# A change to a kernel

A Trainium2 kernel in raw Bass. Each change is traced through the code before it is run; then its result is given, and at the end why.

## The inputs

From the reference program:

~~~python
kernel_name = 'mk_conv_preact_d1_conv_nchw256_r2_0708f7'
_drawn_inputs = setup_inputs
def setup_inputs(seed: int=0):
    np.random.seed(seed)
    _w = jnp.asarray
    def _rec_inputs():
        import jax
        import jax.numpy as jnp
        _gk = jax.random.key(seed)
        x = 7.22e-05 + 1 * jax.random.normal(jax.random.fold_in(_gk, 1), (32, 128, 32, 32), jnp.float32)
        return x
    x = _rec_inputs()
    def _L0_conv_setup():
        import jax, jax.numpy as jnp
        import numpy as np
        EPS = 1e-05
        def _bn(x, gamma, beta, axes, ch_shape):
            mean = jnp.mean(x, axis=axes, keepdims=True)
            var = jnp.var(x, axis=axes, keepdims=True)
            xn = (x - mean) * jax.lax.rsqrt(var + EPS)
            return xn * gamma.reshape(ch_shape) + beta.reshape(ch_shape)
        key = jax.random.key(seed)
        ks = jax.random.split(key, 5)
        b, d, n1, n2 = (32, 128, 32, 32)
        k_dim, h, v = (16, 4, 32)
        n = n1 * n2
        m = n
        std_kv = 1.0 / np.sqrt(d)
        std_q = 1.0 / np.sqrt(d * k_dim)
        return {'x': jax.random.normal(ks[0], (b, d, n1, n2), jnp.float32), 'Wq': jax.random.normal(ks[1], (k_dim * h, d), jnp.float32) * std_q, 'Wk': jax.random.normal(ks[2], (k_dim, d), jnp.float32) * std_kv, 'Wv': jax.random.normal(ks[3], (v, d), jnp.float32) * std_kv, 'E': jax.random.normal(ks[4], (n, m, k_dim), jnp.float32), 'gamma_v': jnp.ones((m,), jnp.float32), 'beta_v': jnp.zeros((m,), jnp.float32), 'gamma_q': jnp.ones((k_dim,), jnp.float32), 'beta_q': jnp.zeros((k_dim,), jnp.float32)}
    _L0_conv_all = _L0_conv_setup()
    _L0_conv_in = {k: v for k, v in _L0_conv_all.items() if k in ('Wq', 'Wk', 'Wv', 'E', 'gamma_v', 'beta_v', 'gamma_q', 'beta_q')}
    del _L0_conv_all
    return {'x': x, 'L0_conv_Wq': _L0_conv_in['Wq'], 'L0_conv_Wk': _L0_conv_in['Wk'], 'L0_conv_Wv': _L0_conv_in['Wv'], 'L0_conv_E': _L0_conv_in['E'], 'L0_conv_gamma_v': _L0_conv_in['gamma_v'], 'L0_conv_beta_v': _L0_conv_in['beta_v'], 'L0_conv_gamma_q': _L0_conv_in['gamma_q'], 'L0_conv_beta_q': _L0_conv_in['beta_q']}
def setup_inputs(seed=0):
    import zlib
    import numpy as np
    out = dict(_drawn_inputs(seed))
    spreads = {'L0_conv_gamma_v': (1.0, 0.2),
     'L0_conv_beta_v': (0.0, 0.1),
     'L0_conv_gamma_q': (1.0, 0.2),
     'L0_conv_beta_q': (0.0, 0.1)}
    factors = {'L0_conv_Wk': 8.0}
    for name, (base, spread) in spreads.items():
        noise = np.random.default_rng([zlib.crc32(name.encode()), seed]).standard_normal(out[name].shape)
        drawn = base * np.exp(spread * noise) if base else spread * noise
        out[name] = jnp.asarray(drawn.astype(out[name].dtype))
    for name, factor in factors.items():
        out[name] = (out[name] * factor).astype(out[name].dtype)
    return out
~~~

## The kernel

This version passes the check below. Parts that the changes do not touch are left out, as marked.

~~~python
import concourse.bass as bass
from concourse import mybir
from contextlib import ExitStack
def lambda_conv_kernel(nc: bass.Bass, x, Wq, Wk, Wv, E, gamma_v, beta_v, gamma_q, beta_q, out):
    f32 = mybir.dt.float32
    f32r = mybir.dt.float32r
    ALU = mybir.AluOpType
    ACT = mybir.ActivationFunctionType
    AX = mybir.AxisListType
    P = 128
    B, C, H, W = x.shape
    D = C
    J = H * W // D
    N = H * W
    KD = Wk.shape[0]
    NH = Wq.shape[0] // KD
    V = Wv.shape[0]
    A = P // V
    G = B // A
    BV = B * V
# ... lines 21 to 23 left out
    TN = P // KD
    TILES = N // TN
    PAIRS = TILES // 2
    HALF = P // 2
    BANK = 512
    MJ = J // 2
    BC = BV // 2
    NP = 7
# ... lines 32 to 42 left out
    QS = 3
# ... lines 44 to 47 left out
    def sb(name, shape, dt=f32, stack=ctx):
        return stack.enter_context(nc.sbuf_tensor(name, shape, dt))
    with ctx:
        same_k = sb("same_k", [P, P])
        row_mask = sb("row_mask", [P, TN])
        fold = sb("fold", [P, KD])
        ones = sb("ones", [P, 1])
# ... lines 55 to 66 left out
        q_stats = sb("q_stats", [P, KD, A, 6])
# ... lines 68 to 73 left out
        q_sum = sb("q_sum", [P, KD, 3])
        q_in = sb("q_in", [P, 2, TN, KD])
        q_sq = sb("q_sq", [P, KD])
        q_out = sb("q_out", [P, 2])
        q_tmp = sb("q_tmp", [P, 4])
        q_scale = sb("q_scale", [P, 1])
# ... lines 80 to 87 stand in the diff
        x_more = sb("x_more", [P, SLOTS - MAIN, J * D], stack=early)
        early.close()
        e_hi = sb("e_hi", [P, NP, MJ, TN, KD], f32r)
        e_lo = sb("e_lo", [P, NP, MJ, TN, KD], f32r)
        early = ExitStack()
        top_level = sb("top_level", [P, J // 2, G, KD], stack=early)
        level = sb("level", [P, J // 2, G, KD], stack=early)
        early.close()
        content = sb("content", [P, BV])
        early = ExitStack()
        bn6 = sb("bn6", [P, SLOTS, 2, 2, 3], stack=early)
        v_stats = sb("v_stats", [P, J, A + 1, 6], stack=early)
        early.close()
        q_blk = sb("q_blk", [P, 2 * QT, BH])
        early = ExitStack()
        ident = sb("ident", [P, P], stack=early)
        group_avg = sb("group_avg", [P, P], stack=early)
        w_rows = sb("w_rows", [PC, D], stack=early)
        w_cols = sb("w_cols", [D, PC], stack=early)
        early.close()
        head = sb("head", [P, BC])
        early = ExitStack()
        keys = sb("keys", [P, J, G, A, KD], stack=early)
        exp_sum = sb("exp_sum", [P, B * KD], stack=early)
        lam_diag = sb("lam_diag", [P, BV], stack=early)
        key_max = sb("key_max", [P, G, KD], stack=early)
        key_top = sb("key_top", [P, 1], stack=early)
# ... lines 115 to 120 stand in the diff
        v_nat = sb("v_nat", [P, J, BV], stack=early)
        inner = ExitStack()
        x_main = sb("x_main", [P, MAIN, J * D], stack=inner)
        x_t = sb("x_t", [D, 2, J * C], stack=inner)
        q_nat = sb("q_nat", [P, QS, J, KD, G, NH], stack=inner)
        inner.close()
        t_raw = sb("t_raw", [P, 3, MJ, BC], stack=early)
        early.close()
# ... lines 129 to 142 stand in the diff
        FIRST_SLOTS = ((0, 1, 2, 3), (4, 5, 6, 0), (1, 2, 3, 4))
        def raw_block(t, half, col):
            return t[:, half * MJ:(half + 1) * MJ, col * BC:(col + 1) * BC]
        def value_raw(i):
            return (raw_block(v_nat, 0, 0), t_raw[:, 1], t_raw[:, 0], raw_block(v_nat, 0, 1),
                    raw_block(v_nat, 1, 0), t_raw[:, 2], raw_block(v_nat, 1, 1))[i]
        def value_lo(i):
            return (raw_block(b_lo, 0, 0), t_lo[:, 1], t_lo[:, 0], raw_block(b_lo, 0, 1),
                    raw_block(b_lo, 1, 0), t_lo[:, 2], raw_block(b_lo, 1, 1))[i]
        def value_hi(i):
            return v_hi[:, V_HI_SLOT[i]]
        def e_block(tile, half):
            return e_nat[:, tile * TN:(tile + 1) * TN, half * MJ * KD:(half + 1) * MJ * KD
                         ].rearrange("p n (j k) -> p j n k", j=MJ)
# ... lines 157 to 173 left out
        def sem(name):
            return ctx.enter_context(nc.semaphore(name))
# ... lines 176 to 195 left out
        q_stats_done = sem("q_stats_done")
        q_stored = [sem(f"q_stored{i}") for i in range(QS)]
# ... lines 198 to 206 left out
        exp_summed = sem("exp_summed")
        v_var_ready = sem("v_var_ready")
        v_rstd_ready = sem("v_rstd_ready")
        v_affine = sem("v_affine")
        v_normed = sem("v_normed")
        v_normed_act = sem("v_normed_act")
        t_ready = sem("t_ready")
        v_hi_first = sem("v_hi_first")
        v_hi_ready = sem("v_hi_ready")
# ... lines 216 to 222 stand in the diff
        lam_zeroed = sem("lam_zeroed")
        lam_masked = sem("lam_masked")
        lam_spread = sem("lam_spread")
        content_ready = sem("content_ready")
        q_moments = sem("q_moments")
# ... lines 228 to 234 left out
        e_lo_ready = sem("e_lo_ready")
# ... lines 236 to 240 left out
        res_loaded = sem("res_loaded")
# ... lines 242 to 250 left out
        def _(sp):
            def load_x(b, i):
                sp.dma_start(x_in(i), x_v[:, bass.ds(b, 1), :]).then_inc(x_loaded[i], 16)
            def held(value):
                return value if isinstance(value, int) else sp.snap(value)
            def load_e(p, tile):
                n = held(p * (2 * TN) + tile * TN)
                sp.dma_start(e_nat[:, tile * TN:(tile + 1) * TN], e_v[:, bass.ds(n, TN), :]).then_inc(e_loaded[tile], 16)
            def next_e(p):
                sp.wait_ge(e_lo_ready, p * NP + NP - 1)
                load_e(p + 1, 1)
                sp.wait_ge(e_lo_ready, p * NP + NP)
                load_e(p + 1, 0)
# ... lines 264 to 266 left out
            def load_res(grp, half):
                at = held(grp * GN)
                for a in range(A):
                    sp.dma_start(res[a * V:(a + 1) * V, :, half, :],
                                 x_q[:, a * G * NH:(a + 1) * G * NH, bass.ds(at, GN)]).then_inc(res_loaded, 16)
            def store_res(grp, half, begin=0, end=GN, rows=range(G * NH)):
                at = held(grp * GN + begin)
                for a in range(A):
                    sp.dma_start(out_q[:, a * G * NH + rows.start:a * G * NH + rows.stop, bass.ds(at, end - begin)],
                                 res[a * V:(a + 1) * V, rows.start:rows.stop, half, begin:end]).then_inc(res_stored, 16)
            def store_q(a):
                sp.wait_ge(proj_read, 8 * a + 8)
                sp.dma_start(q_dram[:, a], q_nat[:, a % QS].rearrange("p j k g h -> p (j k) (g h)")
                             ).then_inc(q_stored[a % QS], 16)
            for i in range(GB // 2):
                load_x(i, i)
            sp.dma_start(w_rows[0:QC, :], Wq).then_inc(weights_loaded, 16)
            sp.dma_start(w_rows[QC:QC + KC, :], Wk).then_inc(weights_loaded, 16)
            sp.dma_start(w_rows[QC + KC:PC, :], Wv).then_inc(weights_loaded, 16)
            for i in range(GB // 2, SLOTS):
                load_x(i, i)
            sp.dma_start(gam_v[:, :], gamma_v.rearrange("(p j) -> p j", j=J)).then_inc(params_loaded, 16)
            sp.dma_start(bet_v[:, :], beta_v.rearrange("(p j) -> p j", j=J)).then_inc(params_loaded, 16)
            for n in range(TN):
                sp.dma_start(gam_q[n * KD:(n + 1) * KD, :], gamma_q.rearrange("(k a) -> k a", a=1)).then_inc(params_loaded, 16)
                sp.dma_start(bet_q[n * KD:(n + 1) * KD, :], beta_q.rearrange("(k a) -> k a", a=1)).then_inc(params_loaded, 16)
            for b in range(B - SLOTS):
                sp.wait_ge(x_transposed, b + 1)
                load_x(b + SLOTS, b % SLOTS)
                if b % G == 2 and b > G:
                    store_q(b // G - 1)
            load_e(0, 0)
            load_e(0, 1)
            store_q(A - 2)
            store_q(A - 1)
            next_e(0)
            for i in range(QS):
                sp.wait_ge(q_stored[i], 16 * len(range(i, A, QS)))
# ... lines 305 to 311 stand in the diff
            next_e(2)
            sp.wait_ge(q_diag_ready, 2)
            load_q(2, 0)
            sp.wait_ge(res_added, 2)
            store_res(0, 0)
            def even_loads(p, grp, half):
                next_e(p)
                sp.wait_ge(res_added, p)
                store_res(grp - 1, 1 - half)
            def odd_loads(p, grp, half, queries=True):
                next_e(p)
                sp.wait_ge(res_stored, grp * (16 * A))
                load_res(grp + 1, 1 - half)
                if queries:
                    sp.wait_ge(q_diag_ready, p + 1)
                    load_q(grp + 2, half)
            odd_loads(3, 1, 1)
            sp.wait_ge(queried, PPB)
            with sp.Fori(1, BLOCKS - 1) as blk:
                for half in range(2):
                    even_loads(blk * PPB + 2 * half, blk * 2 + half, half)
                    odd_loads(blk * PPB + 2 * half + 1, blk * 2 + half, half)
# ... lines 334 to 336 left out
            sp.wait_ge(res_added, PAIRS - 1)
            store_res(GROUPS - 1, 1, 0, 2 * TN)
            sp.wait_ge(res_added, PAIRS)
            store_res(GROUPS - 1, 1, 2 * TN, GN, range(0, G * NH // 2))
            sp.wait_ge(res_added, PAIRS + 1)
            store_res(GROUPS - 1, 1, 2 * TN, GN, range(G * NH // 2, G * NH))
            sp.wait_ge(res_stored, (GROUPS + 2) * 16 * A)
        @block.gpsimd
        def _(pool):
            steps = [0]
            def link(ins):
                steps[0] += 1
                ins.then_inc(pool_step, 1)
                pool.wait_ge(pool_step, steps[0])
            pool.memset(ident[:], 0.0).then_inc(memsets, 1)
            pool.memset(group_avg[:], 1.0 / (4 * GN_C)).then_inc(memsets, 1)
            pool.memset(row_mask[:], 1.0).then_inc(memsets, 1)
            pool.memset(ones[:], 1.0).then_inc(consts, 1)
# ... lines 355 to 362 left out
            pool.affine_select(out=row_mask[:], in_=row_mask[:], compare_op=ALU.is_ge, fill=0.0, base=0,
                               pattern=[[-KD, TN]], channel_multiplier=1).then_inc(memsets, 1)
# ... lines 365 to 367 left out
            pool.affine_select(out=row_mask[:], in_=row_mask[:], compare_op=ALU.is_ge, fill=0.0, base=KD - 1,
                               pattern=[[KD, TN]], channel_multiplier=-1).then_inc(consts, 1)
            pool.memset(ones_sq[:], 1.0).then_inc(ones_ready, 1)
            pool.memset(lam_diag[:], 0.0).then_inc(lam_zeroed, 1)
            def norm_images(k):
# ... lines 373 to 378 left out
                ins = pool.tensor_tensor(gn_bias[:, sl], gn_out[:, sl, 1], gn_rstd[:, sl], ALU.mult)
# ... lines 380 to 383 left out
                for i in range(sl.start, sl.stop):
                    xi = x_in(i)
                    pool.tensor_scalar(xi, xi, gn_rstd[:, i:i + 1], gn_bias[:, i:i + 1],
                                       ALU.mult, ALU.add).then_inc(x_normed, 1)
            def shift_keys(a):
                pool.wait_ge(key_spread_ready, a + 1)
                pool.tensor_tensor(keys[:, :, :, a], keys[:, :, :, a], key_spread[:].unsqueeze(1).to_broadcast([P, J, G, KD]),
                                   ALU.subtract).then_inc(keys_shifted, 1)
            def sum_keys(a):
                pool.wait_ge(keys_exp, a + 1)
                if a > 0:
                    pool.wait_ge(exp_summed, a)
# ... lines 396 to 398 left out
                pool.tensor_tensor(of_a, level[:, 0], level[:, 1], ALU.add).then_inc(exp_summed, 1)
            def values_rstd(part):
                js = slice(V_PARTS[part].start, V_PARTS[part].stop)
                pool.wait_ge(v_var_ready, part + 1)
                pool.tensor_tensor(v_rstd[:, js], v_var[:, js], minus_half[:, js], ALU.pow).then_inc(v_rstd_ready, 1)
            def first_lo(n):
                pool.wait_ge(e_hi_ready, n + 1 if n < 3 else NP)
                pool.tensor_tensor(e_lo[:, FIRST_SLOTS[0][n]], first_block(n), e_hi[:, FIRST_SLOTS[0][n]].bitcast(f32),
                                   ALU.subtract).then_inc(e_lo_ready, 1 if n < 3 else 4)
# ... lines 408 to 410 left out
            def e_sums(p, first=False):
                pool.wait_ge(e_loaded[1], p * 16 + 16)
                if not first:
                    pool.wait_ge(e_lo_ready, p * NP - NP + 3)
# ... lines 415 to 417 left out
                pool.tensor_tensor(s_buf[:, 1], s_buf[:, 0], e_block(0, 0), ALU.subtract).then_inc(s_ready, 1)
                a21 = e_block(1, 0)
                pool.tensor_tensor(a21, e_block(0, 0), a21, ALU.subtract).then_inc(s_ready, 1)
            def e_last_sum(p):
                pool.wait_ge(e_lo_ready, p * NP + 5)
                pool.wait_ge(s_ready, p * 4 - 4 * PLAIN + 2)
                a12 = e_block(0, 1)
                pool.tensor_tensor(a12, a12, s_buf[:, 1], ALU.subtract).then_inc(s_ready, 1)
# ... lines 426 to 458 left out
        def _(act):
# ... lines 460 to 476 left out
            def exp_keys(a):
                act.wait_ge(keys_shifted, a + 1)
                nc.scalar.activation(keys[:, :, :, a], keys[:, :, :, a], ACT.Exp).then_inc(keys_exp, 1)
            def first_hi(p, n):
# ... lines 481 to 484 left out
                if (p, n) in ((2, 1), (2, 2)):
                    act.wait_ge(first_summed, 4)
# ... lines 487 to 490 left out
            def split_hi(p, i):
# ... lines 492 to 497 left out
                if isinstance(p, int) and p == PLAIN:
                    if i in (1, 2):
                        act.wait_ge(half_done, 3)
                    else:
                        act.wait_ge(first_summed, 12 if i in (3, 4) else 8)
# ... lines 503 to 505 left out
            def first_values_hi(c):
                nc.scalar.activation(v_hi[:, c, 0], v_nat[:, 0, c * BC:(c + 1) * BC], ACT.Identity, bias=v_shift[:, 0:1],
                                     scale=v_scale[:, 0:1]).then_inc(v_hi_first if c == 0 else v_hi_ready, 1)
            def values_hi(j):
                s = (0, 4)[j // MJ]
                nc.scalar.activation(v_hi[:, s:s + 2, j % MJ], v_nat[:, j].rearrange("p (c v) -> p c v", c=2), ACT.Identity,
                                     bias=v_shift[:, j:j + 1], scale=v_scale[:, j:j + 1]).then_inc(v_hi_ready, 1)
            def normalise(j):
                act.wait_ge(v_hi_ready, j + 1)
                nc.scalar.activation(v_nat[:, j], v_nat[:, j], ACT.Identity, bias=v_shift[:, j:j + 1],
                                     scale=v_scale[:, j:j + 1]).then_inc(v_normed_act, 1)
            def t_hi(i, n):
                act.wait_ge(t_ready, n)
                nc.scalar.activation(value_hi(i), value_raw(i), ACT.Copy).then_inc(t_hi_ready, 1)
# ... lines 520 to 526 left out
            for a in range(A):
                if a >= QS:
                    act.wait_ge(q_stored[a % QS], 16 * (a // QS))
                    act.wait_ge(q_stats_done, a - QS + 1)
                for i in range(G):
# ... lines 532 to 539 left out
                    elif a > 0:
                        read_proj(8 * a - 1, a - 1, G - 1, (a - 1) % QS)
# ... lines 542 to 547 left out
            read_proj(B - 1, A - 1, G - 1, (A - 1) % QS)
            exp_keys(2)
            act.wait_ge(v_affine, 1)
            first_values_hi(0)
            first_values_hi(1)
            values_hi(1)
# ... lines 554 to 569 stand in the diff
            nc.scalar.activation(content[:], ps_b[:, 1], ACT.Copy).then_inc(content_ready, 1)
            def norm_queries(p, i, part):
                if part.start == 0:
                    if i % 2 == 0:
                        act.wait_ge(q_blk_loaded[i // 2], (p // PPB) * 16 + 16)
                    if i % 2 == 0 and not (isinstance(p, int) and p == 0):
# ... lines 576 to 578 left out
                for n in part:
                    ins = nc.scalar.activation(to[:, n], of, ACT.Identity, bias=q_shift_n[:, n:n + 1], scale=q_scale_n[:, n:n + 1])
                if part.stop == TN:
# ... lines 582 to 594 left out
            act.wait_ge(q_stored[0], 32)
            act.wait_ge(q_stats_done, A)
            t_hi(1, 2)
            t_hi(2, 2)
            first_hi(2, 3)
            act.wait_ge(q_affine, 1)
            norm_queries(0, 0, ALL)
# ... lines 602 to 609 stand in the diff
            for i in range(PLAIN, PPB):
                pair(i, i, False)
            with act.Fori(1, BLOCKS - 1) as blk:
                for i in range(PPB):
                    pair(blk * PPB + i, i, False)
# ... lines 615 to 617 left out
        def _(dve):
            steps = [0]
            def link(ins):
                steps[0] += 1
                ins.then_inc(dve_step, 1)
                dve.wait_ge(dve_step, steps[0])
            dve.wait_ge(consts, 6)
            link(nc.vector.tensor_reduce(fold[:], ident[:].rearrange("p (m k) -> p k m", k=KD), AX.X, ALU.add))
            nc.vector.tensor_copy(same_k[:].rearrange("p (m k) -> p m k", k=KD),
                                  fold[:].unsqueeze(1).to_broadcast([P, TN, KD])).then_inc(same_k_ready, 1)
            def gn_moments(k, part=None, halves=range(2)):
                b, count = BATCHES[k]
                part = part or range(count)
# ... lines 631 to 642 left out
                nc.vector.tensor_scalar(sets[:, :, 2], sets[:, :, 2], 4.0 / (J * D), EPS, ALU.mult, ALU.add).then_inc(gn_stats, 1)
# ... lines 644 to 653 left out
            def some_query_stats(a, ks):
                dve.wait_ge(proj_read, 8 * a + 8)
                for k in ks:
                    ins = nc.vector.bn_stats(q_stats[:, k, a], q_nat[:, a % QS, :, k].rearrange("p j g h -> p j (g h)"))
                return ins
            def split_lo(p, i):
                dve.wait_ge(e_hi_ready, p * NP + i + 1)
                nc.vector.tensor_tensor(e_lo[:, i], e_source(i), e_hi[:, i].bitcast(f32),
                                        ALU.subtract).then_inc(e_lo_ready, 1)
            def first_lo(p, n):
                if (p, n) == (1, 0):
                    dve.wait_ge(e_lo_ready, NP)
                dve.wait_ge(e_hi_ready, p * NP + (n + 1 if n < 3 else NP))
                nc.vector.tensor_tensor(e_lo[:, FIRST_SLOTS[p][n]], first_block(n), e_hi[:, FIRST_SLOTS[p][n]].bitcast(f32),
                                        ALU.subtract).then_inc(e_lo_ready, 1 if n < 3 else 4)
            def value_split_lo(i):
                nc.vector.tensor_tensor(value_lo(i), value_raw(i), value_hi(i).bitcast(f32),
                                        ALU.subtract).then_inc(v_lo_ready, 1)
            def t_split_lo(i, n):
                dve.wait_ge(t_hi_ready, n)
                nc.vector.tensor_tensor(value_lo(i), value_raw(i), value_hi(i).bitcast(f32),
                                        ALU.subtract).then_inc(t_lo_ready, 1)
# ... lines 676 to 682 left out
            def keys_top(a):
# ... lines 684 to 687 left out
                nc.vector.tensor_scalar(key_diag[:], ident[:], key_top[:], None, ALU.mult).then_inc(key_diag_ready, 1)
# ... lines 689 to 729 left out
            some_query_stats(0, range(14, KD)).then_inc(q_stats_done, 1)
# ... lines 731 to 742 left out
            some_query_stats(1, range(10, KD)).then_inc(q_stats_done, 1)
# ... lines 744 to 748 left out
            def evacuate_head(p, odd):
                dve.wait_ge(product_done, p * NP - PLAIN * NP + 1)
                ins = nc.vector.tensor_tensor(head[:], BANK_OF[odd][0], content[:, 0:BC], ALU.add)
                if odd:
                    for t in range(2):
                        ins = nc.vector.tensor_tensor(pos[:, odd, t, BC:BV], bank_d, content[:, BC:BV], ALU.add)
# ... lines 755 to 782 left out
            def evacuate_first(p):
                for n, (bank, t, col) in enumerate(BANKS[n] for n in FINISH[p]):
                    cols = (left, right)[col]
                    dve.wait_ge(first_summed, p * 4 + n + 1)
                    if n == 0 and p > 1:
                        dve.wait_ge(queried, p - 1)
                    nc.vector.tensor_tensor(pos[:, p % 2, t, cols], bank, content[:, cols], ALU.add
                                            ).then_inc(evacuated, 4 if n == 0 else 1)
            def add_out(p):
                if p % 2 == 0:
                    dve.wait_ge(res_loaded, (p // 2 + 1) * (16 * A))
                dve.wait_ge(queried, p + 1)
                r = res[:, :, (p // 2) % 2, (p % 2) * 2 * TN:(p % 2 + 1) * 2 * TN].rearrange("v f (t n) -> v f t n", t=2)
                s = ps_b[:, 0, 0:BANK].rearrange("v (t f n) -> v f t n", t=2, n=TN)
                nc.vector.tensor_tensor(r, s, r, ALU.add).then_inc(res_added, 1)
            def add_group(p, half):
                dve.wait_ge(res_loaded, p * (8 * A) + 16 * A)
                dve.wait_ge(queried, p + 2)
                r = res[:, :, half].rearrange("v f (t n) -> v f t n", t=4)
                s = ps_b[:, 0].rearrange("v (t f n) -> v f t n", t=4, n=TN)
                nc.vector.tensor_tensor(r, s, r, ALU.add).then_inc(res_added, 2)
            def add_half(p, half):
                dve.wait_ge(queried, p + 1 + half)
                rows = slice(half * G * NH // 2, (half + 1) * G * NH // 2)
                r = res[:, :, (p // 2) % 2, (p % 2) * 2 * TN:(p % 2 + 1) * 2 * TN].rearrange("v f (t n) -> v f t n", t=2)
                s = ps_b[:, 0, half * BANK:(half + 1) * BANK].rearrange("v (t f n) -> v f t n", t=2, n=TN)
# ... lines 809 to 828 stand in the diff
                link(nc.vector.tensor_tensor(sets[:, :, :, 0], sets[:, :, :, 1], sets[:, :, :, 1], ALU.mult))
                link(nc.vector.tensor_reduce(q_sum[:], sets.rearrange("p k n s -> p k s n"), AX.X, ALU.add))
                link(nc.vector.scalar_tensor_tensor(q_sq[:], q_sum[:, :, 2], 1.0 / (G * J * NH // 2), q_sum[:, :, 0], ALU.mult, ALU.add))
                nc.vector.tensor_copy(q_in[:, 0], q_sum[:, :, 1].unsqueeze(1).to_broadcast([P, TN, KD]))
                nc.vector.tensor_copy(q_in[:, 1], q_sq[:].unsqueeze(1).to_broadcast([P, TN, KD])).then_inc(q_moments, 1)
            def query_affine():
                dve.wait_ge(q_averaged, 1)
                link(nc.vector.tensor_copy(q_out[:], q_ps))
                link(nc.vector.tensor_tensor(q_tmp[:, 2:3], q_out[:, 0:1], q_out[:, 0:1], ALU.mult))
                link(nc.vector.tensor_tensor(q_tmp[:, 0:1], q_out[:, 1:2], q_tmp[:, 2:3], ALU.subtract))
                nc.vector.tensor_scalar(q_tmp[:, 0:1], q_tmp[:, 0:1], EPS, None, ALU.add).then_inc(q_var_ready, 1)
                dve.wait_ge(q_rstd_ready, 1)
                link(nc.vector.tensor_tensor(q_scale[:], q_tmp[:, 1:2], gam_q[:], ALU.mult))
                link(nc.vector.tensor_tensor(q_tmp[:, 3:4], q_out[:, 0:1], q_scale[:], ALU.mult))
                link(nc.vector.tensor_tensor(q_shift[:], bet_q[:], q_tmp[:, 3:4], ALU.subtract))
                nc.vector.tensor_scalar(q_scale_n[:], row_mask[:], q_scale[:], None, ALU.mult)
                nc.vector.tensor_scalar(q_shift_n[:], row_mask[:], q_shift[:], None, ALU.mult).then_inc(q_affine, 1)
            value_stats(A - 1, A - 1, range(G - 2))
            def affine(part):
                js = slice(V_PARTS[part].start, V_PARTS[part].stop)
                dve.wait_ge(params_loaded, 16 * (2 + 2 * TN))
                dve.wait_ge(v_rstd_ready, part + 1)
                link(nc.vector.tensor_tensor(v_scale[:, js], v_rstd[:, js], gam_v[:, js], ALU.mult))
                link(nc.vector.tensor_tensor(v_tmp[:, js], v_mv[:, js, 0], v_scale[:, js], ALU.mult))
                nc.vector.tensor_tensor(v_shift[:, js], bet_v[:, js], v_tmp[:, js], ALU.subtract).then_inc(v_affine, 1)
            for part, js in enumerate(V_PARTS):
# ... lines 855 to 859 left out
                link(ins)
# ... lines 861 to 863 left out
            def normalise(j):
                dve.wait_ge(v_affine, 1)
                dve.wait_ge(v_hi_ready, j + 1)
                nc.vector.tensor_scalar(v_nat[:, j], v_nat[:, j], v_scale[:, j:j + 1], v_shift[:, j:j + 1],
                                        ALU.mult, ALU.add).then_inc(v_normed, 1)
            keys_max(A - 1)
            normalise(0)
            keys_top(A - 1)
            normalise(1)
            dve.wait_ge(key_top_spread, A)
            dve.wait_ge(keys_shifted, A - 1)
            nc.vector.tensor_tensor(keys[:, :, :, A - 1], keys[:, :, :, A - 1],
# ... lines 876 to 882 stand in the diff
            dve.wait_ge(q_stored[2], 16)
            dve.wait_ge(q_stats_done, A - 1)
# ... lines 885 to 914 stand in the diff
            evacuate_first(1)
            add_out(0)
            for n in range(3):
                split_lo(PLAIN, n)
            add_out(1)
            t_split_lo(3, 3)
            t_split_lo(5, 4)
            evacuate_first(2)
# ... lines 923 to 975 left out
        def _(pe):
# ... lines 977 to 1027 left out
            for a in range(A):
                for i in range(G):
# ... lines 1030 to 1039 left out
                        turn_key_max(TURNED_AT[b], b - 1)
                    if b in SPREAD_AT:
                        pe.wait_ge(key_spread_ready, SPREAD_AT[b] + 1)
                    if b not in (0, 2):
                        project(b - 1, (i - 1) % G)
                    if b in AVERAGE_AT:
# ... lines 1046 to 1070 stand in the diff
                pe.wait_ge(lam_masked, G)
                for s in range(B // TN):
                    cols = slice(s * TN * V, (s + 1) * TN * V)
                    ins = nc.tensor.matmul(ps_b[:, 1, cols], same_k[:], lam_diag[:, cols], start=True, stop=True)
                ins.then_inc(lam_spread, 1)
            def average_queries():
                pe.wait_ge(q_moments, 1)
                pe.wait_ge(lam_masked, G)
                pe.wait_ge(content_ready, 1)
                for s in range(2):
                    ins = nc.tensor.matmul(q_ps[:, s:s + 1], q_in[:, s].rearrange("p n k -> p (n k)"), inv_p[:],
# ... lines 1082 to 1084 left out
            def plain_sums(p, j, passes, last=False, only=None):
                half, slots_of = j // MJ, FIRST_SLOTS[p]
                order = FINISH[p] if j == J - 1 or p == 0 else FINISH[p - 1]
                for at, (bank, tile, col) in enumerate(BANKS[n] for n in order):
                    if only is not None and at not in only:
                        continue
# ... lines 1091 to 1096 stand in the diff
                    if p > 0 and j == 0:
                        pe.wait_ge(evacuated, p * NP - NP + (4, 5, 6, 7)[at])
                    for n, (e, v) in enumerate(((e_hi, hi), (e_lo, hi), (e_hi, lo))):
                        if n in passes:
                            ins = nc.tensor.matmul(bank, e[:, slot, j % MJ].rearrange("p n k -> p (n k)"), v,
                                                   start=(j == 0 and n == 0), stop=(j == J - 1 and n == 2),
                                                   skip_group_check=True)
                    if last:
                        ins.then_inc(first_summed, 1)
                return ins
            def product(p, odd, i, first=False, js=range(MJ)):
                pe.wait_ge(e_lo_ready, p * NP + i + 1)
# ... lines 1109 to 1111 left out
                hi, lo = value_hi(i), value_lo(i)
                for j in js:
                    for n, (e, v) in enumerate(((e_hi, hi), (e_lo, hi), (e_hi, lo))):
# ... lines 1115 to 1119 left out
            def query_images(odd, bank, groups=range(G)):
                for t in range(2):
                    for g in groups:
                        for a in range(A):
                            cols = slice((g * A + a) * V, (g * A + a + 1) * V)
                            to = bank * BANK + (t * G + g) * V
                            ins = nc.tensor.matmul(ps_b[a * V:(a + 1) * V, 0, to:to + V], pos[:, odd, t, cols],
                                                   q_diag[:, odd, t, (a * G + g) * V:(a * G + g + 1) * V], start=True, stop=True)
# ... lines 1128 to 1140 left out
                    product(p + 2, 0, 1)
                query_images(1, 1).then_inc(queried, 2)
            def query_half(p, half):
                pe.wait_ge(evacuated, p * NP + NP - 1 + half)
                pe.wait_ge(q_diag_ready, p + 1)
# ... lines 1146 to 1168 stand in the diff
                ins = plain_sums(0, j, (2,))
            ins.then_inc(half_done, 1)
            spread_content()
            for at in range(4):
                pe.wait_ge(v_lo_ready, (3, 3, 4, 4)[at])
                for j in range(MJ, J):
                    plain_sums(0, j, (2,), last=(j == J - 1), only=(at,))
            def plain_pair(p):
                pe.wait_ge(e_lo_ready, p * NP + 2)
                for j in range(MJ):
                    ins = plain_sums(p, j, (0, 1, 2))
                    if p == 1 and j == MJ - 2:
# ... lines 1181 to 1186 stand in the diff
                    plain_sums(p, j, (0, 1, 2))
                if p == 1:
                    query(0, first=True)
                plain_sums(p, J - 1, (0, 1, 2), last=True)
            plain_pair(1)
# ... lines 1192 to 1233 left out
~~~

## The check

Each version is built for the chip and then run in the instruction-level simulator with its race detector on. The run must end, and the outputs must be finite and agree with the reference within bounds. A version can fail by a data race, a semaphore race, a deadlock, NaN or inf, wrong values, a read of memory that it has not written, or a refusal by the build. The simulator fills memory that was never written with NaN and refuses most reads of bytes that still belong to an earlier tile. The race detector takes semaphore waits and drains, with what follows from them, as order. Queue order serves between TensorE's matmuls and transposes, except in the row-tile case below; on another engine it does not order a compute instruction's write after an earlier compute instruction's read, whatever the distance. It also counts as data races, when nothing orders them, two engines on one PSUM bank and 32-partition quadrant, reads included; two matmuls from different row tiles of one tiling mode into one bank and quadrant; and two Pool instructions in which different Q7 cores both read or both write the same 16 partitions, the cores being counted from each operand's start partition. A wait on an engine's compute instruction covers its earlier compute instructions. Most reads of SBUF or PSUM bytes last written under another tensor's name are refused, padding included.

## Change 1, to the kernel above

~~~diff
--- before.py
+++ after.py
@@ -80,8 +80,7 @@
         q_shift = sb("q_shift", [P, 1])
         q_scale_n = sb("q_scale_n", [P, TN])
         q_shift_n = sb("q_shift_n", [P, TN])
-        inv_sum = sb("inv_sum", [P, B // TN])
-        inv_mask = sb("inv_mask", [P, B // TN, A])
+        inv_sum = sb("inv_sum", [P, G])
         e_nat = sb("e_nat", [P, 2 * TN, J * KD])
         s_buf = sb("s_buf", [P, 2, MJ, TN, KD])
         early = ExitStack()
@@ -115,6 +114,9 @@
         key_diag = sb("key_diag", [P, P], stack=early)
         key_spread = sb("key_spread", [P, G, KD], stack=early)
         early.close()
+        early = ExitStack()
+        first_b21_lo = sb("first_b21_lo", [P, MJ, BC], f32r, stack=early)
+        early.close()
         res = sb("res", [P, G * NH, 2, GN])
         q_diag = sb("q_diag", [P, 2, 2, B * NH * TN])
         early = ExitStack()
@@ -129,14 +131,19 @@
         b_lo = sb("b_lo", [P, J, BV], f32r)
         t_lo = sb("t_lo", [P, 3, MJ, BC], f32r)
         v_hi = sb("v_hi", [P, NP, MJ, BC], f32r)
+        early = ExitStack()
+        skipped = sb("skipped", [P, 2, BV], stack=early)
+        first_b22_lo = sb("first_b22_lo", [P, MJ, BC], f32r, stack=early)
+        early.close()
         pos = sb("pos", [P, 2, 2, BV])
         ps_a = ctx.enter_context(nc.psum_tensor("ps_a", [P, 2, BV], f32))
         ps_b = ctx.enter_context(nc.psum_tensor("ps_b", [P, 2, BV], f32))
         q_dram = nc.dram_tensor("q_dram", (C, A, J * KD, G * NH), f32).ap()
         bank_a, bank_b, bank_c = ps_a[:, 0, 0:BANK], ps_a[:, 0, BANK:BV], ps_a[:, 1, 0:BANK]
         bank_d = ps_a[:, 1, BANK:BV]
-        sum_ps, q_ps = ps_b[:, 0, P:P + B // TN], ps_b[:, 0, 0:2]
+        sum_ps, q_ps = ps_b[:, 0, P:P + G], ps_b[:, 0, 0:2]
         gn_ps = ps_b[:, 1, 0:GB * 12]
+        lam_ps = ps_b[:, 0, BANK:BANK + G * V]
         turned_ps, spread_ps = ps_b[:, 0, 0:P], ps_b[:, 0, P:2 * P]
         V_HI_SLOT = [0, 2, 3, 1, 4, 6, 5]
         B12_HI_SLOT, B12_LO_SLOT = 1, 6
@@ -216,7 +223,7 @@
         v_lo_ready = sem("v_lo_ready")
         t_hi_ready = sem("t_hi_ready")
         t_lo_ready = sem("t_lo_ready")
-        lam_half = sem("lam_half")
+        lam_part = sem("lam_part")
         half_done = sem("half_done")
         first_summed = sem("first_summed")
         lam_summed = sem("lam_summed")
@@ -305,7 +312,7 @@
             sp.wait_ge(v_var_ready, 2)
             load_q(0, 0)
             load_q(1, 1)
-            sp.wait_ge(lam_summed, 1)
+            sp.wait_ge(first_summed, 8)
             load_res(0, 0)
             load_res(1, 1)
             next_e(1)
@@ -554,16 +561,15 @@
             act.wait_ge(v_affine, 2)
             values_hi(2)
             values_hi(3)
+            act.wait_ge(q_stored[1], 16)
+            act.wait_ge(q_stats_done, 2)
+            values_hi(4)
             normalise(3)
             normalise(2)
             exp_keys(3)
-            act.wait_ge(q_stored[1], 16)
-            act.wait_ge(q_stats_done, 2)
-            values_hi(4)
             for j in range(5, J):
                 values_hi(j)
                 normalise(j - 1)
-            normalise(J - 1)
             for n in range(4):
                 first_hi(1, n)
             act.wait_ge(lam_spread, 1)
@@ -602,8 +608,8 @@
             norm_queries(1, 1, ALL)
             for n in range(3):
                 split_hi(PLAIN, n)
-            t_hi(3, 4)
-            t_hi(5, 3)
+            t_hi(3, 3)
+            t_hi(5, 4)
             norm_queries(2, 2, ALL)
             for n in range(3, NP - 1):
                 split_hi(PLAIN, n)
@@ -809,20 +815,17 @@
                 nc.vector.tensor_tensor(r[:, rows], s[:, rows], r[:, rows], ALU.add).then_inc(res_added, 1)
             def lam_scale():
                 dve.wait_ge(lam_summed, 1)
-                link(nc.vector.reciprocal(inv_sum[:], sum_ps))
-                masks = row_mask[:].rearrange("p (h a) -> p h a", a=A)
-                for half in range(2):
-                    rows = slice(half * HALF, (half + 1) * HALF)
-                    ins = nc.vector.tensor_tensor(inv_mask[rows], inv_sum[rows].unsqueeze(2).to_broadcast([HALF, B // TN, A]),
-                                                  masks[rows, half].unsqueeze(1).to_broadcast([HALF, B // TN, A]), ALU.mult)
+                for a in range(A):
+                    rows = slice(a * V, a * V + KD)
+                    ins = nc.vector.reciprocal(inv_sum[rows], sum_ps[rows])
                 link(ins)
                 dve.wait_ge(lam_zeroed, 1)
-                for half in range(2):
-                    rows = slice(half * HALF, (half + 1) * HALF)
-                    nc.vector.tensor_tensor(
-                        lam_diag[rows].rearrange("p (s h a v) -> p h s a v", h=2, a=A, v=V)[:, half],
-                        ps_b[rows].rearrange("p i (s f) -> p (i s) f", s=2)[:, :, 0:P].rearrange("p s (a v) -> p s a v", v=V),
-                        inv_mask[rows].unsqueeze(3).to_broadcast([HALF, B // TN, A, V]), ALU.mult).then_inc(lam_masked, G // 2)
+                for a in range(A):
+                    rows = slice(a * V, a * V + KD)
+                    nc.vector.tensor_tensor(lam_diag[rows].rearrange("p (g a v) -> p a g v", a=A, v=V)[:, a],
+                                            lam_ps[rows].rearrange("p (g v) -> p g v", v=V),
+                                            inv_sum[rows].unsqueeze(2).to_broadcast([KD, G, V]), ALU.mult
+                                            ).then_inc(lam_masked, G // A)
             def query_moments():
                 dve.wait_ge(q_stats_done, A)
                 sets = q_stats[:].rearrange("p k a (e s) -> p k (a e) s", s=3)
@@ -876,7 +879,6 @@
                                     spread_ps.rearrange("p (g k) -> p g k", k=KD).unsqueeze(1).to_broadcast([P, J, G, KD]),
                                     ALU.subtract).then_inc(keys_shifted, 1)
             some_query_stats(2, range(12, KD)).then_inc(q_stats_done, 1)
-            some_query_stats(A - 1, range(0, 4))
             dve.wait_ge(v_normed, 2)
             dve.wait_ge(v_normed_act, 2)
             nc.vector.tensor_tensor(t_raw[:, 0], raw_block(v_nat, 0, 1), raw_block(v_nat, 0, 0), ALU.subtract).then_inc(t_ready, 1)
@@ -885,30 +887,39 @@
             nc.vector.tensor_tensor(v_hi[:, B12_LO_SLOT], raw_block(v_nat, 0, 1), v_hi[:, B12_HI_SLOT].bitcast(f32),
                                     ALU.subtract).then_inc(v_lo_ready, 1)
             dve.wait_ge(t_ready, 1)
-            dve.wait_ge(lam_half, 1)
+            dve.wait_ge(lam_part, 2)
             nc.vector.tensor_tensor(raw_block(b_lo, 0, 0), raw_block(v_nat, 0, 0), v_hi[:, 0].bitcast(f32),
                                     ALU.subtract).then_inc(v_lo_ready, 1)
-            dve.wait_ge(v_normed_act, J - 2)
+            dve.wait_ge(v_affine, 2)
+            normalise(J - 1)
+            some_query_stats(A - 1, range(0, 6))
+            dve.wait_ge(v_normed, 3)
+            dve.wait_ge(v_normed_act, J - 3)
+            dve.wait_ge(lam_part, 4)
+            dve.wait_ge(exp_summed, A)
+            nc.vector.tensor_tensor(first_b21_lo[:], raw_block(v_nat, 1, 0), value_hi(4).bitcast(f32),
+                                    ALU.subtract).then_inc(v_lo_ready, 1)
+            lam_scale()
+            nc.vector.tensor_tensor(first_b22_lo[:], raw_block(v_nat, 1, 1), value_hi(6).bitcast(f32),
+                                    ALU.subtract).then_inc(v_lo_ready, 1)
+            for n in range(4):
+                first_lo(1, n)
             nc.vector.tensor_tensor(t_raw[:, 1], raw_block(v_nat, 1, 1), t_raw[:, 0], ALU.subtract).then_inc(t_ready, 1)
-            dve.wait_ge(t_ready, 2)
-            nc.vector.tensor_tensor(t_raw[:, 2], raw_block(v_nat, 1, 0), t_raw[:, 1], ALU.subtract).then_inc(t_ready, 1)
+            dve.wait_ge(content_ready, 1)
+            evacuate_first(0)
             dve.wait_ge(v_lo_ready, 1)
             b12 = raw_block(v_nat, 0, 1)
             nc.vector.tensor_tensor(b12, raw_block(v_nat, 1, 1), b12, ALU.subtract).then_inc(t_ready, 1)
-            dve.wait_ge(t_ready, 4)
-            dve.wait_ge(lam_half, 2)
-            value_split_lo(4)
-            lam_scale()
+            dve.wait_ge(t_ready, 3)
             value_split_lo(6)
-            for n in range(4):
-                first_lo(1, n)
-            dve.wait_ge(content_ready, 1)
-            evacuate_first(0)
-            some_query_stats(A - 1, range(4, KD)).then_inc(q_stats_done, 1)
+            some_query_stats(A - 1, range(6, KD)).then_inc(q_stats_done, 1)
             query_moments()
             for n in range(3):
                 first_lo(2, n)
+            nc.vector.tensor_tensor(t_raw[:, 2], raw_block(v_nat, 1, 0), t_raw[:, 1], ALU.subtract).then_inc(t_ready, 1)
+            dve.wait_ge(t_ready, 4)
             query_affine()
+            value_split_lo(4)
             t_split_lo(1, 1)
             t_split_lo(2, 2)
             first_lo(2, 3)
@@ -1046,25 +1057,27 @@
                         gn_average(AVERAGE_AT[b], b - 1)
             project(B - 1, G - 1)
             warm(30)
-            def lambda_half(half):
-                if half == 0:
+            def lambda_part(part):
+                if part == 0:
                     pe.wait_ge(keys_exp, A)
-                for j in range(half * MJ, half * MJ + MJ):
-                    if j < 2:
-                        pe.wait_ge(v_normed, j + 1)
-                    else:
-                        pe.wait_ge(v_normed_act, 2 if j < MJ else j - 1)
-                    for s in range(B // TN):
-                        for h in range(2):
-                            g = 2 * s + h
-                            ins = nc.tensor.matmul(ps_b[h * HALF:(h + 1) * HALF, s // 2, (s % 2) * BANK:(s % 2) * BANK + P],
-                                                   keys[:, j, g].rearrange("p a k -> p (a k)"), v_nat[:, j, g * P:(g + 1) * P],
-                                                   start=(j == 0), stop=(j == J - 1))
-                ins.then_inc(lam_half, 1)
+                    pe.wait_ge(v_normed, 2)
+                else:
+                    pe.wait_ge(v_normed_act, (0, 2, 4, 5)[part])
+                if part == A - 1:
+                    pe.wait_ge(v_normed, 3)
+                for j in (2 * part, 2 * part + 1):
+                    for g in range(G):
+                        for a in range(A):
+                            ins = nc.tensor.matmul(lam_ps[a * V:a * V + KD, g * V:(g + 1) * V], keys[:, j, g, a],
+                                                   v_nat[:, j, (g * A + a) * V:(g * A + a + 1) * V],
+                                                   start=(j == 0 and g == 0), stop=(j == J - 1), skip_group_check=True)
+                ins.then_inc(lam_part, 1)
             def sum_lambdas():
                 pe.wait_ge(exp_summed, A)
-                for s in range(B // TN):
-                    ins = nc.tensor.matmul(sum_ps[:, s:s + 1], exp_sum[:, s * P:(s + 1) * P], ones[:], start=True, stop=True)
+                for g in range(G):
+                    for a in range(A):
+                        ins = nc.tensor.matmul(sum_ps[a * V:a * V + KD, g:g + 1],
+                                               exp_sum[:, (g * A + a) * KD:(g * A + a + 1) * KD], ones[:], start=True, stop=True)
                 ins.then_inc(lam_summed, 1)
             def spread_content():
                 pe.wait_ge(same_k_ready, 1)
@@ -1091,6 +1104,8 @@
                     hi = v_hi[:, (0, 4)[half] + col, j % MJ]
                     if j < MJ and col == 1:
                         lo = v_hi[:, B12_LO_SLOT, j]
+                    elif j >= MJ and p < 2 - col:
+                        lo = (first_b21_lo, first_b22_lo)[col][:, j % MJ]
                     else:
                         lo = b_lo[:, j, col * BC:(col + 1) * BC]
                     slot = slots_of[2 * half + tile]
@@ -1146,23 +1161,20 @@
                 pe.wait_ge(res_added, p)
                 query_images(p % 2, half, range(half * G // 2, (half + 1) * G // 2)).then_inc(queried, 1)
             pe.wait_ge(e_lo_ready, 2)
-            for j in range(MJ):
+            for j in range(J):
                 if j == 0:
                     pe.wait_ge(v_hi_first, 1)
                     plain_sums(0, j, (0, 1), only=(0, 1))
+                if j == MJ:
+                    pe.wait_ge(e_lo_ready, NP)
                 pe.wait_ge(v_hi_ready, j + 1)
                 plain_sums(0, j, (0, 1), only=(2, 3) if j == 0 else None)
-                if j == 0:
+                if j == 1:
                     turn_key_max(A - 1, B)
-                if j == 1:
+                if j == 2:
                     spread_key_top(A - 1)
-            lambda_half(0)
-            pe.wait_ge(e_lo_ready, NP)
-            for j in range(MJ, J):
-                pe.wait_ge(v_hi_ready, j + 1)
-                plain_sums(0, j, (0, 1))
-                if j == MJ + 1:
-                    lambda_half(1)
+                if j >= MJ:
+                    lambda_part(j - MJ)
             sum_lambdas()
             pe.wait_ge(v_lo_ready, 2)
             for j in range(MJ):
@@ -1181,6 +1193,7 @@
                         average_queries()
                 ins.then_inc(half_done, 1)
                 pe.wait_ge(e_lo_ready, p * NP + NP)
+                pe.wait_ge(v_lo_ready, (0, 5, 6)[p])
                 if p == 2:
                     query(1)
                 for j in range(MJ, J - 1):
~~~

### Trace

1. Hunks in order.
 - `inv_sum` becomes [128,8]; `inv_mask` goes.
 - `first_b21_lo` (8 KiB) sits in a closed stack before `res`. `skipped` and `first_b22_lo` (8 KiB each) sit in one before `pos`.
 - `sum_ps` is 8 columns; `lam_ps` is `ps_b[:, 0, 512:768]`.
 - `lam_half` becomes `lam_part`.
 - SP: `wait_ge(lam_summed, 1)` before `load_res(0, 0)` becomes `wait_ge(first_summed, 8)`.
 - ACT: `values_hi(4)` moves up with its two waits, `normalise(J - 1)` goes, and the `t_hi` counts swap.
 - DVE: new `lam_scale`; the tail is reordered around `first_lo(1)`, `evacuate_first(0)`, `query_moments`, `first_lo(2)` and `query_affine`.
 - PE: `lambda_part`, `sum_lambdas`, a new `lo` choice, a `v_lo_ready` wait in `plain_pair`, and a merged j loop.

2. Buffers. `keys` is 8·8·4·16 floats, 16 KiB, then `exp_sum` 2 KiB and `lam_diag` 4 KiB. `first_b21_lo` covers the first 8 KiB of `keys`. Its write follows `wait_ge(lam_part, 4)` (all PE key reads) and `wait_ge(exp_summed, A)` (Pool reads). `res` is 32·2·GN floats; `add_out` slices halves of 2·TN, so GN = 32 and `res` is 8 KiB, exactly over `first_b21_lo`. `first_b22_lo` covers `pos[:, 1]`; it is read for p = 0 only, and `evacuate_first(1)` waits `first_summed` 5. Growth is nil.

3. PSUM accumulation. Is `start=(j == 0 and g == 0)` enough for eight column groups? Each a has its own quadrant (start partition 0, 32, 64, 96; 16 rows). The Trainium skill's PSUM page states that a first matmul clears the bits of its bank and quadrant, and that later ones overwrite where bits are clear. At j = 0, g = 1..7 find clear columns and overwrite; j = 1..7 add. `turned_ps` and `spread_ps` lie in another bank. The sums are sound.

4. `lam_scale`. Rows a·32..a·32+15 of `sum_ps` and `lam_ps` are written by PE before `lam_summed`. `link(ins)` orders the last reciprocal and those before it. `lam_diag` elsewhere is zero from the Pool memset, behind `lam_zeroed`. `same_k` adds partitions equal modulo 16, and row a·32+k keeps k. `lam_masked` receives 4·2 = 8 = G.

5. Value counts. ACT `normalise` runs for j = 3, 2, 4, 5, 6: five increments. `lambda_part` 1 needs 2, part 2 needs 4, part 3 needs 5 and `v_normed` 3 for j = 7 on DVE. DVE's `wait_ge(v_normed_act, J - 3)` is 5. `v_lo_ready` goes 1 (B12 low), 2, 3 (b21), 4 (b22), 5 (`value_split_lo(6)`), 6 (`value_split_lo(4)`), matching (3,3,4,4) and (0,5,6). `t_ready` goes 1, 2, 3 (b12), 4 (t_raw 2), which `t_hi(3, 3)` and `t_hi(5, 4)` match.

6. Early cycle check. DVE waits `lam_part` 2 before b_lo(0,0). PE reaches part 1 at j = 5, needing `v_hi_ready` 6; ACT's `values_hi(5)` follows `exp_keys(3)`, which needs `keys_shifted` 4 from DVE after `key_top_spread`, given by PE at j = 2. DVE did that before this wait. This chain closes.

7. The moved SP wait. `first_summed` gains 4 for p = 0, and the next four only from `plain_sums(p, J - 1, (0, 1, 2), last=True)` inside `plain_pair(1)`. So 8 means the last sums of pair 1 are finished, which does protect `first_b21_lo` from `load_res(0, 0)`. But what lies behind the wait on SP? The program goes `wait_ge(first_summed, 8)`, two `load_res`, `next_e(1)`. `next_e(1)` issues `load_e(2, 1)` and `load_e(2, 0)`, the only loads of E pair 2.

8. Does anything before the eighth increment need pair 2? On PE, `plain_pair(1)` runs `query(0, first=True)` before its `last=True` sums. The body of `query` is left out, but `query_images` reads `q_diag[:, 0]`, and `query_half` shows the wait `q_diag_ready, p + 1`. That data comes from ACT `norm_queries(0, 0, ALL)`, which stands after `act.wait_ge(q_affine, 1)` and also after `first_hi(2, 3)`.

9. `q_affine` is raised at the end of DVE `query_affine()`. In the new DVE order this comes after `for n in range(3): first_lo(2, n)`. `first_lo(2, 0)` waits `e_hi_ready` ≥ 2·7+1 = 15. Pairs 0 and 1 supply 14, so the fifteenth comes from ACT `first_hi(2, 0)`, which splits pair 2 of `e_nat`. The waits of `first_hi` are left out; `e_sums` shows the convention `e_loaded ≥ p * 16 + 16`, so pair 2 needs 48, given only by `load_e(2, ...)`.

10. The ring:
 - SP holds `load_e(2, ...)` until `first_summed` 8.
 - PE holds that until `query(0)` has `q_diag`.
 - ACT holds `q_diag` until `first_hi(2, 3)` and `q_affine`.
 - DVE holds `q_affine` until `first_lo(2, 0..2)`.
 - These need pair 2, which SP holds.

 Could another load break it? `next_e(0)` loads pair 1 only, and `next_e(2)` is later on SP. Could `first_summed` reach 8 elsewhere? In the printed code p = 0 has exactly four `last` increments, and PE issues in order. The old wait, `lam_summed` 1, lay before all of this, so the ring is new.

11. Remaining places. `load_q(0, 0)` and `load_q(1, 1)` precede the SP wait, so queries are not what blocks. `average_queries` in `plain_pair(1)` needs `q_moments`, given by DVE before `first_lo(2)`; it passes. `evacuate_first(0)` needs `content_ready`, whose chain ends before the ring. No earlier failure shows in the printed lines.

12. Weighing. The lambda rewrite and the aliases hold. The moved SP wait closes a four-engine ring on every schedule, with only the hidden waits of `query` and `first_hi` inferred from their data needs. The forecast is a hang with SP at `first_summed` 8, PE in `query(0)` and DVE at `e_hi_ready` 15.

Verdict before the run: it deadlocks (chance of passing: 4 in 100).

### Result

The version deadlocked.

~~~text
DeadlockException: Deadlock detected!
simulate(): machine quiescent with 45 timeline(s) still parked — deadlock:
  core 0 I-1110: parked on SemWait { wait: SyncWait { sync_type: semaphore, id: 169, ant_name: Some("e_loaded0"), wait_mode: sem_ge_imm, wait_value: Some(48), wait_reg: None }, receive_overhead_ns: 4 }
  core 0 I-146: parked on SemWait { wait: SyncWait { sync_type: semaphore, id: 158, ant_name: Some("first_summed"), wait_mode: sem_ge_imm, wait_value: Some(8), wait_reg: None }, receive_overhead_ns: 0 }
  core 0 I-2013: parked on SemWait { wait: SyncWait { sync_type: semaphore, id: 172, ant_name: Some("e_hi_ready"), wait_mode: sem_ge_imm, wait_value: Some(15), wait_reg: None }, receive_overhead_ns: 7 }
  core 0 I-3945: parked on SemWait { wait: SyncWait { sync_type: semaphore, id: 178, ant_name: Some("q_diag_ready"), wait_mode: sem_ge_imm, wait_value: Some(1), wait_reg: None }, receive_overhead_ns: 29 }
[cut]
~~~

## Trying a fix

Steps 7 to 10 found it. The message shows `first_summed` 8, `e_loaded0` 48, `e_hi_ready` 15 and `q_diag_ready` 1. The last sums of `plain_pair(1)` still read `first_b21_lo`, so `wait_ge(first_summed, 8)` is kept as the guard of both `load_res` calls; only `next_e(1)` is moved ahead of it.

~~~diff
--- before.py
+++ after.py
@@ -313,8 +313,8 @@
             load_q(0, 0)
             load_q(1, 1)
+            next_e(1)
             sp.wait_ge(first_summed, 8)
             load_res(0, 0)
             load_res(1, 1)
-            next_e(1)
             next_e(2)
             sp.wait_ge(q_diag_ready, 2)
~~~

`next_e(1)` waits for `e_lo_ready` 13 and 14, which DVE reaches in `first_lo(1)` before pair 2 is needed. The loads then feed `first_hi(2)`, the queries and the eighth `first_summed`. `add_out(0)`, the first printed user of `res`, follows `evacuate_first(1)`, which needs that count anyway. The semaphore totals and buffer guards stay. The remaining risk is a race or wrong value in the reordered DVE tail that the deadlock hid; the printed aliases and counts make it modest. Chance of passing: 86 in 100.

The patched version failed with a semaphore race.

~~~text
SemaphoreRace: DVE (I-2053) waits for semaphore $180 res_loaded >= 64, which can be met by SP (I-150) (incremented it to 16), SP (I-151) (incremented it to 32), SP (I-152) (incremented it to 48), SP (I-153) (incremented it to 64) and also by SP (I-154) (incremented it to 80), SP (I-155) (incremented it to 96), SP (I-156) (incremented it to 112), SP (I-157) (incremented it to 128): on hardware the wait may pass after either.
~~~

### A second try, on top of the first

The deadlock is gone, but the first patch fell short: its new order exposes a race. The DVE wait for `res_loaded` 64 is `add_out(0)`, with p = 0. `load_res(0, 0)` raises the count in four steps to 64; `load_res(1, 1)` follows without a wait and raises it to 128. A DMA's packets are spread over engines that nothing orders, so increments of the second group may fill the first group's count. Before the patch, `next_e(1)` stood behind both groups, and the pair 2 splits ahead of `add_out(0)` waited for its loads, which likely ordered all eight increments before the DVE wait. Moving `next_e(1)` back behind both groups would bring the deadlock back. The second group must therefore start after the first group's count, so SP has to wait for 16 * A between the calls.

~~~diff
--- before.py
+++ after.py
@@ -316,4 +316,5 @@
             sp.wait_ge(first_summed, 8)
             load_res(0, 0)
+            sp.wait_ge(res_loaded, 16 * A)
             load_res(1, 1)
             next_e(2)
~~~

The increments to 80 through 128 now come after the four that the DVE wait counts, so they cannot stand in for them. The SP wait needs only the DMAs just issued, so it adds no ring, and totals stay. `load_res(2, 0)` comes after `store_res(0, 0)` has finished, and pair 3's E loads, issued after `load_res(1, 1)`, likely order the 128 count before it. A hidden race at that count or a wrong value later remains the risk. Chance of passing: 86 in 100.

The patched version passed the check.

The run confirms that both faults are gone under the check; the patched version was not run on a chip. The patch cures and keeps the change, but gives up the overlap of the first two residual loads. "SP has to wait" is too strong: a DVE wait for 128 in `add_out(0)`, in place of the wait for 64, would also count both groups. The try calls it only likely that pair 3's loads order the 128 count; this rests partly on left-out lines.

## Why change 1 failed

The rule of the first fault: an in-order queue holds back everything behind a wait, so that wait must not need work queued behind it. Before the change SP waited for `lam_summed`, which is raised before pair 1 and needs nothing of E pair 2. The first patch keeps the later wait for the residual loads, which write over `first_b21_lo`, and takes only the E loads out from behind it.

The rule of the second fault: an increment that a wait does not count is safe when it is ordered after the wait, or after the increments that the wait counted. The SP wait between the two groups supplies the latter. The original order, with both residual groups ahead of the pair 2 loads, passed without it, likely because those loads had to finish before `add_out(0)`.

A chip would hang too: the code's waits form the cycle, and the debugging page of the Trainium skill lists unsatisfiable waits as a hang.

The trace in hindsight. The forecast was right. Step 10 decided it, with steps 7 to 9 supplying the edges. Steps 8 and 9 rested on left-out bodies: the waits inside `query` and `first_hi` were inferred from their data needs, and the first message bears both out. That run left the aliases, sums and value counts of steps 2 to 5 open; the patched version keeps them and passes, which bears them out as a whole. The semaphore race on `res_loaded` belongs to the first patch's order, which the trace did not consider.

To carry over. When a wait on an in-order queue is swapped for a later event, list everything queued behind it, here the loads of the next E pair, and check whether the new event needs any of it through the other engines. When a load is then moved ahead of others, check which semaphore counts its old place kept in order.
